# A change to a kernel

A Trainium2 kernel in raw Bass. Each change is traced through the code before it is run; then its result is given, and at the end why.

## The inputs

From the reference program:

~~~python
kernel_name = 'mk_gnn_preln_d2_gnn_r8_9b3e1d'
~~~

The reference program's inputs, by name, type and shape:

~~~text
x: float32 [6250, 64]
src: int32 [206250]
dst: int32 [206250]
edge_attr_64: float32 [206250, 64]
edge_weight: float32 [206250]
node_vec: float32 [6250]
node_vec1: float32 [6250, 1]
node_vec1_n2: float32 [6250, 1]
L0_gnn_gate_w1: float32 [4, 64, 128]
L0_gnn_gate_w2: float32 [4, 1, 64]
L0_gnn_msg_w1: float32 [4, 128, 128]
L0_gnn_msg_w2: float32 [4, 64, 128]
L1_gnn_prob_w: float32 [1, 64]
L1_gnn_review_score_w: float32 [1, 64]
L1_gnn_review_w: float32 [64, 64]
~~~

## The kernel

This version passes the check below. Parts that the changes do not touch are left out, as marked.

~~~python
import concourse.bass as bass
import numpy as np
from concourse import mybir
from contextlib import ExitStack
F32, F32R, I32 = mybir.dt.float32, mybir.dt.float32r, mybir.dt.int32
ALU = mybir.AluOpType
ACT = mybir.ActivationFunctionType
AX = mybir.AxisListType
P = 128
N = 6250
D = 64
E = 206250
# ... lines 13 to 18 left out
B = T * P
NB = 4 * -(-E // (4 * B))
# ... lines 21 to 25 left out
NK = 6
# ... lines 27 to 32 left out
HID = NK * P
WT = HID + 2
# ... lines 35 to 45 left out
def gnn(nc, x, src, dst, src_rows, dst_rows, dst_all, edge_attr, edge_weight, node_vec, node_vec1, node_vec1_n2,
        w1, gate_w2, msg_w2, prob_w, score_w, review_w, out):
    ctx = ExitStack()
    with ctx:
# ... lines 50 to 80 left out
        before = sb("before", [P, P])
        w1_sb = sb("w1_sb", [P, NK * P])
# ... lines 83 to 99 left out
        w1_near = sb("w1_near", [D, HID])
# ... lines 101 to 107 left out
        w1_far = sb("w1_far", [P, HID])
        w1_high = sb("w1_high", [P, HID], F32R)
        window = [sb(f"window{j}", [P, WT], F32R) for j in range(2)]
# ... lines 111 to 115 left out
        earlier = src_offset[:, T * W0:T * W0 + T * P].rearrange("p (t e) -> p t e", t=T)
# ... lines 117 to 121 left out
        ends_hot = [sb(f"ends_hot{j}", [P, B], F32R) for j in range(2)]
        dst_rows_sb = [sb(f"dst_rows_sb{j}", [P, T, P], I32) for j in range(2)]
        work = sb("work", [P, 2 * RUN])
        runs = [work[:, a * RUN:(a + 1) * RUN] for a in range(2)]
        hidden = [work[:, k * B:(k + 1) * B] for k in range(NK)]
        scaled = [work[:, NK * B:(NK + 1) * B], work[:, (NK + 1) * B:(NK + 2) * B], sb("scaled2", [P, B])]
# ... lines 128 to 186 left out
        hidden_done = sem("hidden_done")
# ... lines 188 to 241 left out
        window_in = [sem(f"window_in{j}") for j in range(2)]
        ends_parts_ready = sem("ends_parts_ready")
        ends_hot_ready = sem("ends_hot_ready")
        hot_T_ready = sem("hot_T_ready")
# ... lines 246 to 278 left out
        def wait(eng, s, value):
            if not (isinstance(value, int) and value <= 0):
                eng.wait_ge(s, value)
# ... lines 282 to 297 left out
        def early(b):
            return isinstance(b, int) and b < 2
        def first_four(b):
            return isinstance(b, int) and b < 4
        def is_last(b):
            return isinstance(b, int) and b == NB - 1
        def is_last_two(b):
            return isinstance(b, int) and b >= NB - 2
# ... lines 306 to 339 left out
        def _(sp):
# ... lines 341 to 361 left out
            def load0(b, half, j):
                if not (isinstance(b, int) and b < 2):
# ... lines 364 to 373 left out
            def load0_windows(b, quad, m):
                j = m % 2
                if not early(b):
                    sp.wait_ge(hidden_done, NK * (b - 1))
                    settle(sp)
                first = sp.value_load(first_src[0:1, bass.ds(b, 1)], min_val=0, max_val=N)
                for a in range(2):
                    at = D + a * WIN0
                    sp.dma_start(window[j][at:at + WIN0, :].bitcast(F32),
                                 window_table[bass.ds(first, WIN0), a, :]).then_inc(window_in[j], 16)
                if not early(b):
                    sp.wait_ge(hot_T_ready, b - 1)
                    settle(sp)
                sp.dma_start(dst_rows_sb[j][D:P, :, :],
                             by_src[bass.ds(b, 1)].broadcast_to([P - D, T, P])).then_inc(window_in[j], 16)
                if not (isinstance(b, int) and b >= NB - 4):
# ... lines 390 to 438 left out
            def load1(b, half, j):
                if isinstance(b, int) and b < 2:
                    sp.wait_ge(dup_step, 4 * NB)
                    sp.wait_ge(gathered[j], 128 * (NB // 2))
                    sp.wait_ge(hidden_done, NK * NB)
# ... lines 444 to 456 left out
            def load1_windows(b, quad, m):
                if first_four(b):
# ... lines 459 to 492 left out
        def _(pool):
# ... lines 494 to 508 left out
            def gather0(b, half, j):
                pool.wait_ge(edge_in[j], 48 * (half + 1))
                if not (isinstance(b, int) and b < 2):
# ... lines 512 to 531 left out
                for t in range(T):
                    scatter_tile(b, j, t)
            def edges0(b, half, j):
                if not is_last_two(b):
                    gather0(b + 2, half + 1, j)
                scatter0(b, half, j)
            def gather0_windows(b, quad, m):
                pool.wait_ge(index_in[m], 16 * (quad + 1))
                if not first_four(b):
                    pool.wait_ge(transposed, b - 3)
                    pool.wait_ge(weight_ready, b - 3)
                settle(pool)
                gather0_tiles(m, 0)
            def gather0_tiles(m, begin):
                for t in range(begin, begin + T // 2):
                    pool.indirect_dma_start(
                        out=ends[m][:, t, :], out_offset=None, in_=split_table,
                        in_offset=bass.IndirectOffsetOnAxis(ap=src_windows[m][:, t:t + 1], axis=0)).then_inc(gathered0[m], 16)
            def add_rows(quad, m):
                first = pool.value_load(first_src[0:1, bass.ds(4 * quad + m, 1)], min_val=0, max_val=N)
                if m == 0:
                    pool.wait_ge(quad_copied, quad + 1)
                    settle(pool)
                if not (isinstance(quad, int) and quad == 0 and m == 0):
                    pool.wait_ge(quad_added, 64 * quad + 16 * m)
# ... lines 557 to 563 stand in the diff
                    gather0_windows(b + 3, quad + (m + 3) // 4, (m + 3) % 4)
                if adds:
# ... lines 566 to 571 stand in the diff
            for t in range(NT):
                if t >= 2:
                    pool.wait_ge(row_out[t % 2], 16 * (t // 2))
                nc.gpsimd.tensor_copy(table_row[t % 2][:, :, HID:WT].bitcast(F32), tails[:, t, :, :]).then_inc(tail_ready, 1)
            fit = fits(pool)
            with pool.If(fit):
                pool.wait_ge(tables_split, 32)
                pool.wait_ge(lists_stored, 48)
# ... lines 580 to 585 stand in the diff
                    add_rows(NQ - 1, m)
                pool.wait_ge(quad_added, 64 * NQ)
                pool.sem_inc(sums0_landed, 1)
            with pool.Else():
                pool.wait_ge(tables, 32)
                gather0(0, 0, 0)
                gather0(1, 0, 1)
                pool.wait_ge(zeroed, 16 * 5 * COPIES)
                blocks(pool, edges0)
            with pool.If(fit):
                for c in range(NCH):
                    pool.wait_ge(part_in[c % 2], 16 * (c // 2 + 1))
                    pool.sem_inc(part_sum, 1)
            with pool.Else():
                for c in range(NCH):
                    pool.wait_ge(part_in[c % 2], 16 * COPIES * (c // 2 + 1))
                    nc.gpsimd.tensor_tensor(parts[c % 2][:, 0, :, :], parts[c % 2][:, 0, :, :],
                                            parts[c % 2][:, 1, :, :], ALU.add).then_inc(part_sum, 1)
            def gather1(b, half, j):
                pool.wait_ge(edge_in1[j], 80 * (half + 1))
                if not (isinstance(b, int) and b < 2):
                    pool.wait_ge(terms1_step, 4 * (b - 1))
                settle(pool)
                for t in range(T):
                    pool.indirect_dma_start(
# ... lines 611 to 625 left out
            def gather1_windows(b, quad, m):
                pool.wait_ge(edge_in1w[m], 48 * (quad + 1))
                if not first_four(b):
# ... lines 629 to 634 left out
            def add_window(quad):
# ... lines 636 to 638 left out
                if not (isinstance(quad, int) and quad == 0):
# ... lines 640 to 643 left out
            def edges1_windows(b, quad, m):
                gather1_windows(b, quad, m)
                if m == 2 and not first_four(b):
# ... lines 647 to 665 left out
        def _(act):
# ... lines 667 to 681 left out
            def scale_chunk(b, k):
                act.wait_ge(hidden_done, NK * b + k + 1)
                wait(act, hidden_ready, NK * b + k + 1 - NL)
                nc.scalar.activation(scaled[k % NL][:, :], ps_hidden[k % NL][:, :], ACT.Copy,
                                     scale=SLOPE).then_inc(scaled_ready, 1)
            def scale_beta(b, half):
                act.wait_ge(second_done, NK * b + NK)
# ... lines 689 to 695 left out
            def edges0(b, half, j):
                begun = not (isinstance(b, int) and b == 0)
                if begun:
                    scale_beta(b - 1, 0)
                scale_chunk(b, 0)
                if begun:
                    scale_beta(b - 1, 1)
                scale_chunk(b, 1)
                scale_chunk(b, 2)
                scale_chunk(b, 3)
                act.wait_ge(second_done, NK * b + 2)
# ... lines 707 to 709 left out
                if begun:
# ... lines 711 to 715 left out
                scale_chunk(b, 4)
                if begun:
                    copy_sum(b - 1, 1)
                scale_chunk(b, 5)
                if begun:
                    copy_sum(b - 1, 2)
                    copy_sum(b - 1, 3)
            def copy_ends(b, j):
                act.wait_ge(transposed, b + 1)
                wait(act, hidden_done, NK * (b - 1))
                nc.scalar.activation(ends_parts[j][:, :], ps_T[:, :], ACT.Copy).then_inc(ends_parts_ready, 1)
                nc.scalar.activation(ends_hot[j][0:D, :], ps_T[0:D, :], ACT.Copy).then_inc(ends_hot_ready, 1)
            def scale_pair(b, a):
                act.wait_ge(pair_done, 2 * b + a + 1)
                wait(act, beta_ready, 2 * (b - 1) + a + 1)
                nc.scalar.activation(beta_scaled[:, a * B:(a + 1) * B], ps_beta[a][:, :], ACT.Copy,
                                     scale=SLOPE).then_inc(beta_scaled_ready, 1)
            def copy_quad(quad):
                act.wait_ge(summed, quad + 1)
                wait(act, quad_added, 64 * quad)
                nc.scalar.activation(quad_sum[:, :], ps_sum[:, 0:W0], ACT.Copy).then_inc(quad_copied, 1)
            def copy_gates(b):
                act.wait_ge(gates_done, b + 1)
                wait(act, gates_turned, b)
                nc.scalar.activation(gates_T, ps_alpha[:, 0:2 * P], ACT.Copy).then_inc(gates_copied, 1)
            def scale_alpha(b):
                act.wait_ge(gates_turned, b + 1)
                wait(act, alpha_ready, b)
                nc.scalar.activation(alpha_scaled[:, :].rearrange("p (t c r) -> p t c r", c=2, r=2), alpha_turned, ACT.Copy,
                                     scale=SLOPE).then_inc(alpha_scaled_ready, 1)
            def exp_alpha(b):
                act.wait_ge(alpha_ready, b + 1)
                wait(act, weight_ready, b)
                nc.scalar.activation(alpha_exp[:, :, :].rearrange("p t h -> p (t h)"), alpha[:, :],
                                     ACT.Exp).then_inc(exp_ready, 1)
            def edges0_windows(b, quad, m):
                j = m % 2
                begun = not (isinstance(b, int) and b == 0)
                if begun:
                    scale_pair(b - 1, 1)
                scale_chunk(b, 2)
                if m == 1 and not first_four(b):
                    copy_quad(quad - 1)
                scale_chunk(b, 3)
                if not is_last(b):
                    copy_ends(b + 1, 1 - j)
                scale_chunk(b, 4)
                copy_gates(b)
                scale_pair(b, 0)
                scale_chunk(b, 5)
                if not is_last(b):
                    scale_chunk(b + 1, 0)
                scale_alpha(b)
                if not is_last(b):
                    scale_chunk(b + 1, 1)
                exp_alpha(b)
            def copy_column(t):
                act.wait_ge(h_turned, t + 1)
                if t >= 2:
                    act.wait_ge(projected, 2 * (t - 1))
                nc.scalar.activation(h_T[t % 2][:, :], column_bank(t)[0:D, 0:P], ACT.Copy).then_inc(h_T_ready, 1)
            nc.scalar.activation(w1_high[:, :], w1_far[:, :], ACT.Copy).then_inc(w_high_ready, 1)
            copy_column(0)
            copy_column(1)
            for t in range(NT):
                j = t % 2
                for k, n in enumerate((B, HID - B)):
                    act.wait_ge(projected, 2 * t + k + 1)
                    if t >= 2:
                        act.wait_ge(row_out[j], 16 * (t // 2))
                    nc.scalar.activation(table_row[j][:, 0, k * B:k * B + n], project_bank(t, k)[:, 0:n],
                                         ACT.Copy).then_inc(high_ready, 1)
                if t + 2 < NT:
                    copy_column(t + 2)
                if t == 1:
                    for a in range(2):
                        act.wait_ge(parts_split, a + 1)
                        if a == 0:
                            act.dma_start(nodes(split_table)[:, :, 0:D], h_parts[0]).then_inc(tables_split, 16)
                        else:
                            act.dma_start(nodes(split_table)[:, :, D:2 * D + 1], table_sb[:, :, :]).then_inc(tables_split, 16)
            for n, (k, inward, of, _) in enumerate(TURNS[:-1]):
                for i in range(2):
                    act.wait_ge(sort_turned, 4 * n + i + 1)
                    if inward or k == SORT_BITS:
                        nc.scalar.activation(runs[1 - of][:, i * B:(i + 1) * B], turn_banks[i][:, :],
                                             ACT.Copy).then_inc(sort_moved, 1)
                    else:
                        nc.scalar.activation(runs[1 - of][:, i * B:(i + 1) * B], turn_banks[i][:, :],
                                             ACT.Copy, scale=signs[:, k - RUN_BITS:k - RUN_BITS + 1]).then_inc(sort_moved, 1)
            fit = fits(act)
            with act.If(fit):
                zero_sums1(1)
                copy_ends(0, 0)
                scale_chunk(0, 0)
                scale_chunk(0, 1)
                fours(act, edges0_windows)
                scale_pair(NB - 1, 1)
                copy_quad(NQ - 1)
            with act.Else():
                zero_sums1(T)
                blocks(act, edges0)
                scale_beta(NB - 1, 0)
                scale_beta(NB - 1, 1)
                for t in range(T):
                    copy_sum(NB - 1, t)
            act.wait_ge(sqrt_in, 2)
            nc.scalar.activation(stat[:, 2, :], stat[:, 1, :], ACT.Sqrt).then_inc(sqrt_out, 1)
            act.wait_ge(step, STEPS_TABLE1)
            act.dma_start(nodes(src_table), table_sb[:, :, :]).then_inc(tables, 16)
            def copy_sum1(b, j):
                act.wait_ge(summed1_done, b + 1)
                if not (isinstance(b, int) and b < 2):
                    for t in range(T):
                        act.wait_ge(scattered1[t], 16 * (b - 1))
                nc.scalar.activation(summed1[j][:, :, :].rearrange("p t w -> p (t w)"), ps_beta[j][:, :],
                                     ACT.Copy).then_inc(summed1_ready, 1)
            def edges1(b, half, j):
                act.wait_ge(dot_step, 4 * b + 4)
                wait(act, terms1_step, 4 * b)
                nc.scalar.activation(gates[:, :, :].rearrange("p a t -> p (a t)"),
                                     dots[:, :, :].rearrange("p a t -> p (a t)"), ACT.Sigmoid).then_inc(gates_ready, 1)
                if not (isinstance(b, int) and b == 0):
                    copy_sum1(b - 1, 1 - j)
            def edges1_windows(b, quad, m):
                act.wait_ge(dot_step, 4 * b + 4)
# ... lines 842 to 844 left out
                if m == 0 and not first_four(b):
# ... lines 846 to 864 left out
        def _(dve):
# ... lines 866 to 892 left out
            def find_targets(b, j, keys, here, before_equal, before_target):
                before_equal()
                nc.vector.tensor_tensor(equal[j][:, :, :], key_rows[j][:, :, :],
                                        keys[j][:, :].unsqueeze(2).broadcast_to([P, T, P]),
                                        ALU.is_equal).then_inc(here, 1)
# ... lines 898 to 906 left out
            def turn_ends(b, j):
                dve.wait_ge(transposed, b + 1)
                wait(dve, hidden_done, NK * (b - 1))
                nc.vector.tensor_copy(ends_T[j][:, :], ps_T[:, :]).then_inc(ends_ready, 1)
            def rectify_chunk(b, k):
                dve.wait_ge(scaled_ready, NK * b + k + 1)
                if not (isinstance(b, int) and b == 0):
                    dve.wait_ge(second_done, NK * (b - 1) + k + 1)
# ... lines 915 to 929 left out
            def targets0(b, j):
                def before_equal():
                    wait_in(b, j)
                    if not (isinstance(b, int) and b < 2):
                        dve.wait_ge(summed, 4 * (b - 1))
                def before_target():
                    if not (isinstance(b, int) and b < 2):
# ... lines 937 to 942 left out
            def edges0(b, half, j):
                halves["half"] = half
                begun = not (isinstance(b, int) and b == 0)
                if begun:
                    rectify_beta(b - 1, 0)
                rectify_chunk(b, 0)
                if begun:
                    rectify_beta(b - 1, 1)
                rectify_chunk(b, 1)
                if begun:
                    weigh_beta(b - 1, 1 - j)
                rectify_chunk(b, 2)
                rectify_chunk(b, 3)
                dve.wait_ge(alpha_scaled_ready, b + 1)
                wait(dve, exp_ready, b)
                nc.vector.tensor_tensor(alpha[:, :], alpha_scaled[:, :], ps_alpha[:, 0:T * H],
                                        ALU.max).then_inc(alpha_ready, 1)
                targets0(b, j)
                rectify_chunk(b, 4)
                dve.wait_ge(exp_ready, b + 1)
                if not (isinstance(b, int) and b < 2):
                    dve.wait_ge(summed, 4 * (b - 1))
                nc.vector.tensor_tensor(terms0[j][:, :, H * D:H * D + H], alpha_exp[:, :, :],
                                        ends[j][:, :, 2 * D:2 * D + 1].broadcast_to([P, T, H]),
                                        ALU.mult).then_inc(weight_ready, 1)
# ... lines 968 to 979 stand in the diff
                    if k < 2:
                        dve.wait_ge(gates_done, b)
                    else:
                        dve.wait_ge(pair_done, 2 * (b - 1) + k // 2)
                nc.vector.tensor_tensor(hidden[k][:, :], scaled[k % NL][:, :], ps_hidden[k % NL][:, :],
                                        ALU.max).then_inc(hidden_ready, 1)
            def rectify_pair(b, a):
                dve.wait_ge(beta_scaled_ready, 2 * b + a + 1)
                nc.vector.tensor_tensor(beta_T[a], beta_scaled[:, a * B:(a + 1) * B], ps_beta[a][:, :],
                                        ALU.max).then_inc(beta_ready, 1)
            def spread_weights(b, quad, m):
                dve.wait_ge(exp_ready, b + 1)
                if m == 0:
                    wait(dve, summed, quad)
                nc.vector.tensor_tensor(terms_quad[m][:, :, H * D:H * D + H], alpha_exp[:, :, :],
                                        ends[m][:, :, 2 * D:2 * D + 1].broadcast_to([P, T, H]),
                                        ALU.mult).then_inc(weight_ready, 1)
            def weigh_pair(b, a, m):
                dve.wait_ge(beta_turned, 2 * b + a + 1)
                dve.wait_ge(weight_ready, b + 1)
                nc.vector.tensor_tensor(
                    terms_quad[m][:, :, a * 2 * D:(a + 1) * 2 * D].rearrange("p t (h d) -> p t h d", d=D),
                    ps_beta[a][:, :].rearrange("p (t h d) -> p t h d", t=T, d=D),
                    terms_quad[m][:, :, H * D + 2 * a:H * D + 2 * a + 2].unsqueeze(3).broadcast_to([P, T, 2, D]),
                    ALU.mult).then_inc(terms_ready, 1)
            def match_src(b, quad, m):
                if m == 0:
                    wait(dve, summed, quad)
                nc.vector.tensor_tensor(hot_quad[m], columns[:, 0:WIN0].unsqueeze(1).broadcast_to([P, T, WIN0]),
# ... lines 1009 to 1015 stand in the diff
                    rectify_pair(b - 1, 1)
                rectify_chunk_windows(b, 2)
                if begun:
                    spread_weights(b - 1, before_quad, before_m)
# ... lines 1020 to 1027 stand in the diff
                rectify_pair(b, 0)
                rectify_chunk_windows(b, 5)
                if not is_last(b):
                    rectify_chunk_windows(b + 1, 0)
                dve.wait_ge(alpha_scaled_ready, b + 1)
                wait(dve, exp_ready, b)
                nc.vector.tensor_tensor(alpha[:, :].rearrange("p (t c r) -> p t c r", c=2, r=2),
                                        alpha_scaled[:, :].rearrange("p (t c r) -> p t c r", c=2, r=2), alpha_turned,
                                        ALU.max).then_inc(alpha_ready, 1)
                if not is_last(b):
                    rectify_chunk_windows(b + 1, 1)
            dst_fours = dst_all_sb.rearrange("p (w e) -> p w e", e=4 * T)
            nc.vector.memset(ones[:, :], 1.0).then_inc(fits_step, 1)
            nc.vector.tensor_copy(first_dst[:, :], dst_all_sb.rearrange("p (w e) -> p w e", e=T)[0:1, :, 0]).then_inc(firsts_ready, 1)
            nc.vector.tensor_copy(first_node[:, :], dst_all_sb.rearrange("p (w e) -> p w e", e=T)[0:1, :, 0]).then_inc(fits_step, 1)
            dve.wait_ge(firsts_spread, 1)
            nc.vector.tensor_tensor(offset[:, :].rearrange("p (w e) -> p w e", e=4 * T), dst_fours,
                                    ps_sum[:, 0:NB].rearrange("p (w a) -> p w a", a=4)[:, :, 0:1]
                                    .broadcast_to([P, NB // 4, 4 * T]), ALU.subtract).then_inc(fits_step, 1)
            dve.wait_ge(fits_step, 3)
            nc.vector.tensor_reduce(out=reach[:, 1:2], in_=offset[:, :], axis=AX.X, op=ALU.max).then_inc(fits_step, 1)
            nc.vector.tensor_reduce(out=reach[:, 2:3], in_=offset[:, :], axis=AX.X, op=ALU.min).then_inc(fits_step, 1)
            nc.vector.tensor_copy(h_parts[0].bitcast(F32R), centered[:, :, :]).then_inc(parts_split, 1)
            dve.wait_ge(parts_split, 1)
            dve.wait_ge(tables, 32)
            nc.vector.tensor_tensor(h_parts[1], centered[:, :, :], h_parts[0], ALU.subtract).then_inc(parts_split, 1)
            nc.vector.memset(tails[:, :, :, 1], 0.0).then_inc(tail_step, 1)
            nc.vector.tensor_copy(tails[:, :, :, 0], node_sb[:, :].unsqueeze(2).broadcast_to([P, NT, 2])).then_inc(tail_step, 1)
            dve.wait_ge(w_high_ready, 1)
            for j in range(2):
                nc.vector.tensor_tensor(window[j][0:D, 0:HID], w1_far[0:D, :], w1_high[0:D, :].bitcast(F32),
                                        ALU.subtract).then_inc(w_low_ready, 1)
            def split_low(t):
                j = t % 2
                for k, n in enumerate((B, HID - B)):
# ... lines 1063 to 1152 left out
            def field_of(bank, shift):
                tiles = bank[:, :].bitcast(I32).rearrange("p (c q) -> p q c", q=P)[:, 0:NQ, :]
                return (tiles, shift, FIELD_MASK, ALU.logical_shift_right, ALU.bitwise_and)
            dst_lists = runs[0][:, 0:NB * T].bitcast(I32).rearrange("p (q c) -> p q c", c=4 * T)
            src_lists = src_offset[:, :].bitcast(I32).rearrange("p (q c) -> p q c", c=4 * T)
            last = 4 * len(TURNS) - 4
            dve.wait_ge(sort_turned, last + 4)
            for i in range(4):
                nc.vector.tensor_scalar(dst_lists[:, :, 4 * i:4 * i + 4], *field_of(turn_banks[i], 0)).then_inc(dst_listed, 1)
            for i in range(4):
                nc.vector.tensor_scalar(src_lists[:, :, 4 * i:4 * i + 4], *field_of(turn_banks[i], FIELD)).then_inc(field_step, 1)
            dve.wait_ge(field_step, 4)
            dve.wait_ge(quads_spread, 1)
            for i in range(4):
                nc.vector.tensor_tensor(src_offset[:, :].rearrange("p (q c) -> p q c", c=4 * T)[:, :, 4 * i:4 * i + 4],
                                        src_lists[:, :, 4 * i:4 * i + 4],
                                        ps_sum[:, i * P:i * P + NQ].unsqueeze(2).broadcast_to([P, NQ, T]),
                                        ALU.subtract).then_inc(field_step, 1)
            dve.wait_ge(reach_turned, 1)
            dve.wait_ge(field_step, 8)
            nc.vector.tensor_reduce(out=reach[0:1, 7:8], in_=ps_alpha[0:1, 0:P], axis=AX.X,
                                    op=ALU.max).then_inc(fits_step, 1)
            dve.wait_ge(fits_step, 6)
            nc.vector.tensor_scalar(fits_sb[:, :], reach[0:1, 7:8], float(WIN - 1), None,
# ... lines 1177 to 1183 stand in the diff
                rectify_pair(NB - 1, 1)
                spread_weights(NB - 1, NQ - 1, 3)
                match_src(NB - 1, NQ - 1, 3)
                weigh_pair(NB - 1, 0, 3)
                weigh_pair(NB - 1, 1, 3)
            with dve.Else():
                turn_ends(0, 0)
                blocks(dve, edges0)
                rectify_beta(NB - 1, 0)
                rectify_beta(NB - 1, 1)
                weigh_beta(NB - 1, 1)
            for c in range(NCH):
                q = parts[c % 2]
                dve.wait_ge(part_sum, c + 1)
                link(nc.vector.tensor_scalar(empty[:, :].unsqueeze(2), q[:, 0, :, W0 - 1:W0], 0.0, None, ALU.is_equal))
                link(nc.vector.tensor_tensor(inverse[:, :, :], q[:, 0, :, H * D:H * D + H],
                                             empty[:, :].unsqueeze(2).broadcast_to([P, CH, H]), ALU.add))
                link(nc.vector.reciprocal(inverse[:, :, :], inverse[:, :, :]))
                link(nc.vector.tensor_scalar(inverse[:, :, :], inverse[:, :, :], 1e-16, 1.0 / H, ALU.add, ALU.mult))
                for t in range(CH):
                    last = nc.vector.tensor_tensor(q[:, 1, t, 0:H * D].rearrange("p (h d) -> p h d", h=H),
                                                   q[:, 0, t, 0:H * D].rearrange("p (h d) -> p h d", h=H),
                                                   inverse[:, t, :].unsqueeze(2).broadcast_to([P, H, D]), ALU.mult)
                link(last)
# ... lines 1208 to 1219 left out
            def edges1(b, half, j):
                def before_equal():
                    dve.wait_ge(edge_in1[j], 80 * (half + 1))
                    if not (isinstance(b, int) and b < 2):
# ... lines 1224 to 1226 left out
                def before_target():
                    for t in range(T):
                        if isinstance(b, int) and b < 2:
# ... lines 1230 to 1247 left out
                if not (isinstance(b, int) and b < 2):
# ... lines 1249 to 1269 left out
            def edges1_windows(b, quad, m):
# ... lines 1271 to 1273 left out
                nc.vector.tensor_tensor(hot[m % 2][:, :, :], columns[:, :].unsqueeze(1).broadcast_to([P, T, WIN]),
                                        offset[:, bass.ds(b * T, T)].unsqueeze(2).broadcast_to([P, T, WIN]),
                                        ALU.is_equal).then_inc(hot_ready, 1)
# ... lines 1277 to 1323 left out
        def _(pe):
# ... lines 1325 to 1330 left out
            def first_product(b, k, j):
                if k == 0:
                    pe.wait_ge(ends_ready, b + 1)
                wait(pe, hidden_ready, NK * b + k + 1 - NL)
                nc.tensor.matmul(ps_hidden[k % NL][:, :], w1_sb[:, k * P:(k + 1) * P], ends_T[j][:, :],
                                 start=True, stop=True).then_inc(hidden_done, 1)
# ... lines 1337 to 1344 left out
            def first_product_windows(b, k, half, j):
                if k == 0:
                    pe.wait_ge(ends_hot_ready, b + 1)
                    pe.wait_ge(hot_T_ready, b + 1)
                    pe.wait_ge(window_in[j], 48 * (half + 1))
                wait(pe, hidden_ready, NK * b + k + 1 - NL)
                o = ps_hidden[k % NL][:, :]
                nc.tensor.matmul(o, w1_high[:, k * P:(k + 1) * P], ends_parts[j][:, :], start=True, stop=False)
                nc.tensor.matmul(o, window[j][:, k * P:(k + 1) * P], ends_hot[j][:, :],
                                 start=False, stop=True).then_inc(hidden_done, 1)
            def second_product(b, k):
                pe.wait_ge(hidden_ready, NK * b + k + 1)
# ... lines 1357 to 1375 left out
            def gate_product(b):
                pe.wait_ge(hidden_ready, NK * b + 2)
                wait(pe, gates_copied, b)
                for f in range(2):
                    for c in range(2):
                        at = (2 * f + c) * WIN0
                        last = nc.tensor.matmul(ps_alpha[at:at + WIN0, 0:2 * P], gate_w2_sb[:, c, :],
                                                hidden[c].rearrange("p (i f e) -> p i f e", f=2, e=P)[:, :, f, :],
                                                start=True, stop=True)
                last.then_inc(gates_done, 1)
# ... lines 1386 to 1392 left out
            def pair_product(b, a):
                pe.wait_ge(hidden_ready, NK * b + 2 * a + 4)
                wait(pe, terms_ready, 2 * (b - 1) + a + 1)
                for i in range(2):
                    last = nc.tensor.matmul(ps_beta[a][i * D:(i + 1) * D, :], msg_w2_sb[:, 2 * a + i, :],
                                            hidden[2 + 2 * a + i][:, :], start=True, stop=True)
                last.then_inc(pair_done, 1)
            def turn_pair(b, a):
                pe.wait_ge(beta_ready, 2 * b + a + 1)
                for t in range(T):
                    last = nc.tensor.transpose(ps_beta[a][:, t * P:(t + 1) * P], beta_T[a][:, t * P:(t + 1) * P],
                                               ident[:, :])
                last.then_inc(beta_turned, 1)
            def sum_quad(b, quad):
                pe.wait_ge(terms_ready, 2 * b + 2)
                pe.wait_ge(src_hot_ready, b + 1)
                wait(pe, quad_copied, quad)
                for t in range(T):
                    for m in range(4):
                        last = nc.tensor.matmul(ps_sum[m * WIN0:(m + 1) * WIN0, 0:W0], hot_quad[m][:, t, :].bitcast(F32),
                                                terms_quad[m][:, t, :], start=(t == 0), stop=(t == T - 1))
                last.then_inc(summed, 1)
            def edges0_windows(b, quad, m):
                half, j = 2 * quad + m // 2, m % 2
                begun = not (isinstance(b, int) and b == 0)
                first_product_windows(b, 2, half, j)
                first_product_windows(b, 3, half, j)
                if not is_last(b):
                    turn_far(b + 1, quad + (m + 1) // 4, (m + 1) % 4)
                if begun:
                    turn_pair(b - 1, 1)
                first_product_windows(b, 4, half, j)
                gate_product(b)
                pair_product(b, 0)
                first_product_windows(b, 5, half, j)
                if not is_last(b):
                    first_product_windows(b + 1, 0, half + j, 1 - j)
                turn_gates(b)
                turn_pair(b, 0)
                if not is_last(b):
                    first_product_windows(b + 1, 1, half + j, 1 - j)
                pair_product(b, 1)
                if m == 0 and begun:
                    sum_quad(b - 1, quad - 1)
            def edges0(b, half, j):
                begun = not (isinstance(b, int) and b == 0)
                first_product(b, 0, j)
                first_product(b, 1, j)
                first_product(b, 2, j)
                second_product(b, 0)
                first_product(b, 3, j)
                second_product(b, 1)
                if begun:
                    sum_tile(b - 1, 0, 1 - j)
                first_product(b, 4, j)
                second_product(b, 2)
                if begun:
                    sum_tile(b - 1, 1, 1 - j)
                first_product(b, 5, j)
                second_product(b, 3)
                if begun:
                    sum_tile(b - 1, 2, 1 - j)
                if not is_last(b):
                    transpose_ends(b + 1, half + j, 1 - j)
                second_product(b, 4)
                if begun:
                    sum_tile(b - 1, 3, 1 - j)
                second_product(b, 5)
            pe.wait_ge(made, 7)
            pe.wait_ge(loaded, 16 * LOADS)
            pe.wait_ge(fits_step, 1)
# ... lines 1464 to 1471 left out
            for t in range(NT):
                if t == 0:
                    turn_column(0)
                if t < NT - 1:
                    turn_column(t + 1)
                pe.wait_ge(h_T_ready, t + 1)
                for k, n in enumerate((B, HID - B)):
                    wait(pe, low_ready, 2 * (t - 2) + k + 1)
                    nc.tensor.matmul(project_bank(t, k)[:, 0:n], h_T[t % 2][:, :], w1_near[:, k * B:k * B + n],
                                     start=True, stop=True).then_inc(projected, 1)
            def turn_run(of, steps):
                pe.wait_ge(sort_step, steps)
                for i in range(4):
                    for c in range(4):
                        last = nc.tensor.transpose(turn_banks[i][:, c * P:(c + 1) * P],
                                                   runs[of][:, (4 * i + c) * P:(4 * i + c + 1) * P], ident[:, :])
                    last.then_inc(sort_turned, 1)
            for _, _, of, steps in TURNS:
                turn_run(of, steps)
            pe.wait_ge(spread_in, 5)
            nc.tensor.matmul(ps_sum[:, :], beta_scaled[:, 4 * P:5 * P], beta_scaled[:, 0:4 * P], start=True, stop=True).then_inc(quads_spread, 1)
            pe.wait_ge(reach_ready, 1)
            nc.tensor.transpose(ps_alpha[0:1, 0:P], reach[:, 0:1], ident[:, :]).then_inc(reach_turned, 1)
            fit = fits(pe)
            with pe.If(fit):
                turn_far(0, 0, 0)
                first_product_windows(0, 0, 0, 0)
                first_product_windows(0, 1, 0, 0)
                fours(pe, edges0_windows)
                turn_pair(NB - 1, 1)
                sum_quad(NB - 1, NQ - 1)
            with pe.Else():
                transpose_ends(0, 0, 0)
                blocks(pe, edges0)
                for t in range(T):
                    sum_tile(NB - 1, t, 1)
            def edges1(b, half, j):
                pe.wait_ge(terms1_step, 4 * b + 4)
                pe.wait_ge(dup_step1, 4 * b + 1)
                if isinstance(b, int) and b < 2:
                    pe.wait_ge(beta_ready, 2 * NB)
                else:
                    pe.wait_ge(summed1_ready, b - 1)
                for t in range(T):
                    last = nc.tensor.matmul(ps_beta[j][:, t * W1:(t + 1) * W1], equal[j][:, t, :].bitcast(F32), terms1[j][:, t, :],
                                            start=True, stop=True)
                last.then_inc(summed1_done, 1)
            def edges1_windows(b, quad, m):
                pe.wait_ge(terms1_step, 4 * b + 4)
                pe.wait_ge(hot_ready, b + 1)
                if m == 0:
                    if first_four(b):
                        pe.wait_ge(beta_ready, 2 * NB)
                    else:
                        pe.wait_ge(window_copied, quad)
                for t in range(T):
# ... lines 1528 to 1591 left out
~~~

## The check

Each version is built for the chip and then run in the instruction-level simulator with its race detector on. The run must end, and the outputs must be finite and agree with the reference within bounds. A version can fail by a data race, a semaphore race, a deadlock, NaN or inf, wrong values, a read of memory that it has not written, or a refusal by the build. The simulator fills memory that was never written with NaN and refuses most reads of bytes that still belong to an earlier tile.

## Change 1, to the kernel above

~~~diff
--- before.py
+++ after.py
@@ -557,7 +557,14 @@
                     settle(pool)
                 pool.dma_start(sums0[0][bass.ds(first, WIN0), :], quad_sum[m * WIN0:(m + 1) * WIN0, :],
                                accum_op=ALU.add).then_inc(quad_added, 16)
+            def match_near(b, half, j):
+                pool.wait_ge(window_in[j], 48 * (half + 1))
+                wait(pool, hidden_done, NK * (b - 1))
+                nc.gpsimd.tensor_scalar(ends_hot[j][D:P, :], dst_rows_sb[j][D:P, :, :].rearrange("p t e -> p (t e)"),
+                                        window[j][D:P, HID:HID + 1].bitcast(F32), None,
+                                        ALU.is_equal).then_inc(hot_T_ready, 1)
             def edges0_windows(b, quad, m):
+                half, j = 2 * quad + m // 2, m % 2
                 more = not (isinstance(b, int) and b >= NB - 3)
                 adds = m >= 2 and not first_four(b)
                 if more:
@@ -566,6 +573,8 @@
                     add_rows(quad - 1, 2 * m - 4)
                 if more:
                     gather0_tiles((m + 3) % 4, T // 2)
+                if not is_last(b):
+                    match_near(b + 1, half + j, 1 - j)
                 if adds:
                     add_rows(quad - 1, 2 * m - 3)
             pool.wait_ge(tail_step, 2)
@@ -580,6 +589,7 @@
                 for b in range(3):
                     gather0_windows(b, 0, b)
                     gather0_tiles(b, T // 2)
+                match_near(0, 0, 0)
                 pool.wait_ge(zeroed, 16 * 5 * COPIES)
                 fours(pool, edges0_windows)
                 for m in range(4):
@@ -968,12 +978,6 @@
                 rectify_chunk(b, 5)
                 if not is_last(b):
                     turn_ends(b + 1, 1 - j)
-            def match_near(b, half, j):
-                dve.wait_ge(window_in[j], 48 * (half + 1))
-                wait(dve, hidden_done, NK * (b - 1))
-                nc.vector.tensor_scalar(ends_hot[j][D:P, :], dst_rows_sb[j][D:P, :, :].rearrange("p t e -> p (t e)"),
-                                        window[j][D:P, HID:HID + 1].bitcast(F32), None,
-                                        ALU.is_equal).then_inc(hot_T_ready, 1)
             def rectify_chunk_windows(b, k):
                 dve.wait_ge(scaled_ready, NK * b + k + 1)
                 if not (isinstance(b, int) and b == 0):
@@ -1009,7 +1013,6 @@
                                         src_offset[:, bass.ds(b * T, T)].unsqueeze(2).broadcast_to([P, T, WIN0]),
                                         ALU.is_equal).then_inc(src_hot_ready, 1)
             def edges0_windows(b, quad, m):
-                half, j = 2 * quad + m // 2, m % 2
                 begun = not (isinstance(b, int) and b == 0)
                 before_quad, before_m = quad - (m == 0), (m + 3) % 4
                 if begun:
@@ -1020,8 +1023,6 @@
                     match_src(b - 1, before_quad, before_m)
                     weigh_pair(b - 1, 0, before_m)
                 rectify_chunk_windows(b, 3)
-                if not is_last(b):
-                    match_near(b + 1, half + j, 1 - j)
                 if begun:
                     weigh_pair(b - 1, 1, before_m)
                 rectify_chunk_windows(b, 4)
@@ -1177,7 +1178,6 @@
                                     ALU.is_le).then_inc(fits_ready, 1)
             fit = fits(dve)
             with dve.If(fit):
-                match_near(0, 0, 0)
                 rectify_chunk_windows(0, 0)
                 rectify_chunk_windows(0, 1)
                 fours(dve, edges0_windows)
~~~

### Trace

1. Hunks in order.
   - Pool gains `match_near`: reads `dst_rows_sb[j]` and `window[j]` column HID, writes `ends_hot[j][D:P]`, waits on `window_in[j]` and `hidden_done`, increments `hot_T_ready`. Pool's `edges0_windows` gains `half, j`.
   - Pool calls it for b+1 between `gather0_tiles` and the second `add_rows`.
   - Pool calls it for block 0 after the three opening gathers.
   - DVE loses the function, then the `half, j` line, then the call in the body, then the block 0 call.

2. Are names or indices broken? The eight old lines 1020-1027 are all in the hunk: `match_src`, `weigh_pair`, `rectify_chunk_windows(b, 3)`, the removed pair, `if begun`, `weigh_pair`, `rectify_chunk_windows(b, 4)`. None that remain use `half` or `j`. Index check: b=0 gives half 0, j 0, call (1, 0, 1); b=1 gives half 0, j 1, call (2, 1, 0); b=3 gives half 1, j 1, call (4, 2, 0), as block 4 needs. The last call is at b=NB-2 for NB-1, so there are NB increments in total.

3. Is the operation legal on Pool? All operands are SBUF: int32 input, an fp32 `[64, 1]` scalar, F32R output, 64 partitions from 64. The Trainium skill bars only PSUM from GpSimd and calls it slower for elementwise work. It does not say whether every ALU compare exists there. The input and output dtypes are those of the removed DVE line, and equality of small integers does not depend on the engine. A small doubt remains.

4. Are reads ordered after the loads? Each load of block b puts 16+16+16 on `window_in[j]`. Block 0 waits for 48, block 2 for 96 on slot 0, so every DMA must have ended. The next load of that slot needs `hidden_done` at NK*(b-1). For b=2 that is 6, after PE finished block 0, which waited on `hot_T_ready` 1. The row load also waits directly on `hot_T_ready` b-1 = 1. Both sources are protected while Pool reads.

5. Is `ends_hot[j]` overwritten while PE reads it? Pool waits for NK*(b-1); for block 2 that is 6, all of block 0's chunks. PE waits for `hot_T_ready` b+1 before block b. ACT writes only `ends_hot[j][0:D]`, disjoint partitions. The cross-core warning on consecutive Pool instructions does not bite: the inputs came from DMAs, whose semaphore is waited on.

6. Does Pool now block in a cycle? At Pool b, `gather0_windows(b + 3)` waits for `transposed` b and `weight_ready` b, then `match_near(b+1)` follows.
   - b=0: the first-four branch omits those waits; `match_near(1)` has value 0, no hidden wait.
   - b=1: `weight_ready` 1 comes from `spread_weights(0)` in DVE trip 1, after `rectify_chunk_windows(1, 2)`. PE's chunk (1,2) needs `hot_T_ready` 2, given in Pool trip 0.
   - Middle, b=4: `weight_ready` 4 is `spread_weights(3)`, needing `hot_T_ready` 5 from Pool trip 3. It has m=3, so no `summed` wait.
   - b=6: `add_rows(0, 0)` waits for `quad_copied` 1. ACT does that copy in trip 5 after `summed` 1, from PE at the end of trip 4. Those products need at most block 5's match, then block 6's from Pool trip 5 for later chunks. No dependence on block 7's match, which Pool is about to issue.
   - Last trips: `more` is false from NB-3, and matches up to NB-1 follow adds of an already finished quad. Acyclic.

7. Could the index load for gather b+3 depend on a later match? Lines after `b >= NB - 4` are left out. The printed part of SP trip b-1 needs `hot_T_ready` b-2, long past. Opening: `match_near(0)` stands before the `zeroed` wait and after gathers that the passing Pool order already had.

8. Did DVE lose a needed wait? It loses `window_in` and `hidden_done`. `hidden[0]` shares `work` with `dst_lists`, perhaps still being stored. But `rectify_chunk_windows(0, 0)` waits for `scaled_ready` 1, from ACT after `hidden_done` 1, from PE after `hot_T_ready` 1, from Pool, which waited for `lists_stored` 48 before its gathers. The chain covers it. The `hidden` writes of later blocks wait for `gates_done` or `pair_done`; PSUM reads follow `scaled_ready`.

9. Is `hot_T_ready` met by mixed increments? Only Pool raises it now, in one FIFO queue, one per block; the waits are counts by block.

10. Forecast: a pass. The riskiest new access is Pool's write of `ends_hot[j][D:P]` under PE's reads, closed by `wait(pool, hidden_done, NK * (b - 1))`. Remaining doubts are the Pool compare with F32R output and the left-out SP lines.

Verdict before the run: it passes the check (chance of passing: 80 in 100).

### Result

The version failed with a data race.

~~~text
RaceCondition: Serialization hazard (Pool instruction with Q7 core 4 reading SBUF partitions 64-79 then Pool instruction with Q7 core 0 reading SBUF partitions 64-79): the earlier instruction completes at semaphore $220 >= 64 and engine Pool has only waited for $220 >= 0 when the current instruction issues; two Q7 cores both reading, or both writing, the same 16 SBUF partitions at the same time can corrupt data and hang the Pool engine (seen on trn2 hardware). Make the Pool engine wait for the earlier instruction's completion before it issues the current one.
Earlier instruction:
I-1228 :  PL DMACopy out=[dt.float32@ends0_set+387:[[516, 128], [1, 129]]] in=[dt.float32@split_table_set:[[129, 6272], [1, 129]], dt.int32@src_sb0_set+3:[[4, 128], [1, 1]], R[Pool_last_index_1226]] queue=qPoolDynamic mode=Copy oob_is_err=True cce_op=AluOpType.bypass single_packet=False ant_dge_precooked=False  update:S[gathered0_0]+=16
Current instruction:
I-1258 :  PL TensorScalarPtr wait:S[window_in0]>=48 out=[dt.float32r@ends_hot0_set+32768:[[512, 64], [1, 512]]] in=[dt.int32@dst_rows_sb0_set+32768:[[512, 64], [1, 512]], dt.float32@window0_set+50048:[[770, 64], [1, 1]]] op0=AluOpType.is_equal reverse0=False op1=AluOpType.bypass reverse1=False apply_transpose=False is_tensor_scalar_addr=False is_scalar_tensor_tensor=False is_tensor_tensor_scan=False negate_second_output=False  update:S[hot_T_ready]++1
~~~

## Trying a fix

The message names an ordering fault between two Pool instructions. The earlier, `I-1228`, is block 0's fourth gather: its index operand `src_sb0` at offset 3 covers 128 partitions, so core 4 reads 64-79. It completes at `gathered0[0]` 64. The current one, `I-1258`, is `match_near(0, 0, 0)`: its operands start at 64, so core 0 reads 64-79. Pool waited for `window_in[0]` but for no gather. Step 5 dismissed this because the inputs come from DMAs, which settles data and not the cores. Moving the compare to Pool set it off. Blocks 1 and 2 have the same slip, as has `gather0_tiles` before each later match, and in reverse block 3's gather, which follows `match_near(0, 0, 0)`. Pool must wait for the gathers before a match, and for `hot_T_ready` after it; starting at partition 0 would touch ACT's half.

~~~diff
--- before.py
+++ after.py
@@ -564,4 +564,5 @@
                                         window[j][D:P, HID:HID + 1].bitcast(F32), None,
                                         ALU.is_equal).then_inc(hot_T_ready, 1)
+                pool.wait_ge(hot_T_ready, b + 1)
             def edges0_windows(b, quad, m):
                 half, j = 2 * quad + m // 2, m % 2
@@ -574,4 +575,5 @@
                 if more:
                     gather0_tiles((m + 3) % 4, T // 2)
+                    pool.wait_ge(gathered0[(m + 3) % 4], 16 * T * (quad + (m + 3) // 4 + 1))
                 if not is_last(b):
                     match_near(b + 1, half + j, 1 - j)
@@ -590,4 +592,6 @@
                     gather0_windows(b, 0, b)
                     gather0_tiles(b, T // 2)
+                for b in range(3):
+                    pool.wait_ge(gathered0[b], 16 * T)
                 match_near(0, 0, 0)
                 pool.wait_ge(zeroed, 16 * 5 * COPIES)
~~~

Every gather issued before a match is now complete when the match issues, and every match is complete before the next gather. The waits count only increments that Pool itself has already issued, and later increments follow the waits, so neither a cycle nor a semaphore race should arise. The plain DMAs of `add_rows` already followed unfinished gathers in the passing version. The remaining risk is an earlier Pool instruction in left-out lines, or a data fault that the first message hid. Chance of passing: 80 in 100.

The patched version passed the check.

The run confirms that waiting for the gathers' completion before each match, together with the `hot_T_ready` wait after it, passes the check; it was not run on a chip. The patch cures the fault and keeps the compare on Pool. It gives up overlap: Pool holds back its later instructions until gather b+3 has landed and the match has ended. The patch was not run without the `hot_T_ready` wait, and `settle` is left out of the print, so the need for that wait is not proven.

## Why change 1 failed

The deciding rule comes from the message: two Pool cores must not both read, or both write, the same 16 SBUF partitions at once. Pool's cores are counted from the start partition of the operand.

Before the change the compare ran on DVE, so no Q7 core worked on it beside a gather still in flight.

A chip could be harmed: the hazard is real on trn2, with possible corruption or a hang of Pool, though this program was not run on one.

The trace in hindsight. On the cross-core warning, step 5 tested only for stale data: "the inputs came from DMAs, whose semaphore is waited on." It did not ask which cores read the operands' partitions, nor look at the neighbouring gathers as Pool instructions that read SBUF indices.

The printed code had the facts: `src_windows[m][:, t:t + 1]` for the gathers, the new operand `[D:P, :]` with `D = 64`, and no Pool wait on `gathered0` between them. Step 3 noted "64 partitions from 64" and weighed only legality.

Step 7 saw that `match_near(0)` stands after the gathers and treated the position only as a question of deadlock. Step 10 ranked the write of `ends_hot` under PE's reads as the riskiest access and so missed the one between Pool's own instructions. The patched version leaves the position of each match as it was and adds the missing waits.

To carry over. When a compute instruction moves to Pool, map its cores from the start partition of each operand and check that Pool has waited for the completion of earlier Pool instructions, indirect DMAs included, that read partitions it reads, or write partitions it writes, through another core. Then check the same for the Pool instructions that follow it.
